# A change to a kernel

A Trainium2 kernel in raw Bass. Each change is traced through the code before it is run; then its result is given, and at the end why.

## The inputs

The reference program's inputs, by name, type and shape:

~~~text
x: float32 [16, 64, 256]
ctx_2048: float32 [16, 64, 256]
mask_BxSxS2_ff0: float32 [16, 64, 64]
g_xattn: float32 [2]
g_ffn: float32 [2]
L0_xattn_Wq: float32 [256, 256]
L0_xattn_bq: float32 [256]
L0_xattn_Wk: float32 [256, 256]
L0_xattn_bk: float32 [256]
L0_xattn_Wv: float32 [256, 256]
L0_xattn_bv: float32 [256]
L0_ffn_w_gate: float32 [1024, 256]
L0_ffn_w_up: float32 [1024, 256]
L0_ffn_w_down: float32 [256, 1024]
L0_ffn_ln_weight: float32 [1024]
L1_xattn_ln_w: float32 [256]
L1_xattn_ln_b: float32 [256]
L1_xattn_wq: float32 [2048, 256]
L1_xattn_wq_scale: float32 []
L1_xattn_q_in_scale: float32 [256]
L1_xattn_wqx: float32 [2048, 256]
L1_xattn_wqx_scale: float32 []
L1_xattn_qx_in_scale: float32 [256]
L1_xattn_wk: float32 [1024, 256]
L1_xattn_wk_scale: float32 []
L1_xattn_k_in_scale: float32 [256]
L1_xattn_wv: float32 [1024, 256]
L1_xattn_wv_scale: float32 []
L1_xattn_v_in_scale: float32 [256]
L1_xattn_w_kv_x: float32 [2048, 256]
L1_xattn_qln_w: float32 [128]
L1_xattn_qln_b: float32 [128]
L1_xattn_kln_w: float32 [128]
L1_xattn_kln_b: float32 [128]
L1_xattn_qxln_w: float32 [128]
L1_xattn_qxln_b: float32 [128]
L1_xattn_kxln_w: float32 [128]
L1_xattn_kxln_b: float32 [128]
L1_xattn_wproj: float32 [256, 4096]
L1_xattn_proj_w_scale: float32 []
L1_xattn_proj_in_scale: float32 []
L1_xattn_proj_smooth: float32 [4096]
L1_ffn_W1: float32 [7, 256, 256]
L1_ffn_Wg: float32 [7, 256, 256]
L1_ffn_W2: float32 [7, 256, 256]
L1_ffn_Ws1: float32 [256, 256]
L1_ffn_Wsg: float32 [256, 256]
L1_ffn_Ws2: float32 [256, 256]
L1_ffn_gate_w: float32 [256, 7]
L1_ffn_gate_b: float32 [7]
L1_ffn_biases: float32 [7]
~~~

## The kernel

This version passes the check below. Parts that the changes do not touch are left out, as marked.

~~~python
from contextlib import ExitStack, contextmanager
import concourse.bass as bass
from concourse import mybir
F32 = mybir.dt.float32
F32R = mybir.dt.float32r
BF16 = mybir.dt.bfloat16
U16 = mybir.dt.uint16
ALU = mybir.AluOpType
ACT = mybir.ActivationFunctionType
AX = mybir.AxisListType
P = 128
BATCH, SEQ, E = 16, 64, 256
TOK = BATCH * SEQ
TILES = TOK // P
KT = E // P
ST = 4
GROUPS = TILES // ST
INNER = 1024
HEADS, KV, D = 16, 8, 128
EXPERTS, TOP_K = 7, 3
MAGIC = 1.5 * 2.0 ** 23
FP8_MAX = 448.0
FP8_LEAST = 1.5 * 2.0 ** -6
FP8_SHIFT = 2.0 ** 20
LN_EPS, RMS_EPS, QUANT_EPS = 1e-5, 1e-6, 1e-5
def bcast(ap, axis, n):
    shape = list(ap.shape)
    shape.insert(axis, n)
    return ap.unsqueeze(axis).broadcast_to(shape)
@contextmanager
def phase_semaphores(nc):
    taken = []
    def take(name):
# ... lines 34 to 38 left out
def flamingo_program(nc, t):
    ctx = ExitStack()
    with ctx:
        def sb(name, shape, dt=F32):
            return ctx.enter_context(nc.sbuf_tensor(name, shape, dt))
# ... lines 44 to 47 left out
            "ones": sb("ones", [P, P]),
            "half": sb("neg_half", [P, 32]),
            "gate": sb("gate", [P, 4]),
            "magic": sb("magic", [P, 1]),
        }
        with ExitStack() as right, ExitStack() as left:
            over_tokens = PassWeights(nc, left, k)
            over_context = PassWeights(nc, left, k, over=over_tokens)
            k["xq"] = right.enter_context(nc.sbuf_tensor("xq_all", [P, 4, KT, TOK], BF16, side="right"))
# ... lines 57 to 68 left out
class LayerNorm:
    def __init__(self, nc, c, take, name, k):
# ... lines 71 to 92 left out
    def on_pool(self, pool, s):
        pool.wait_ge(self.ve_done, s + 1)
        self.nc.gpsimd.tensor_tensor(self.rstd[:], self.ve[:], self.k["half"][:, 0:ST], ALU.pow).then_inc(self.rstd_done, 1)
class PassWeights:
    CH = 512
    NQ, NK = HEADS * D // 512, KV * D // 512
    def __init__(self, nc, c, k, over=None):
        cross = over is not None
        L = "x" if cross else "c"
        def sb(name, shape, dt=F32):
            return c.enter_context(nc.sbuf_tensor(f"{L}_{name}", shape, dt))
        self.nc, self.k, self.cross, self.L = nc, k, cross, L
        if cross:
            self.w_hi, self.w_lo, self.p_hi, self.p_lo = over.w_hi, over.w_lo, over.p_hi, over.p_lo
            self.w_ctx, self.staging = sb("w_ctx", [P, 2 * self.NK, KT, self.CH]), sb("staging", [P, 2 * self.NK, KT * self.CH])
        self.smooth, self.ismooth = sb("smooth", [P, HEADS]), sb("ismooth", [P, HEADS])
        self.insc, self.wsc, self.sc = sb("insc", [P, 3, KT]), sb("wsc", [P, 3]), sb("sc", [P, 3, KT])
        self.lnp, self.pscale, self.coef = sb("lnp", [P, 4]), sb("pscale", [P, 2]), sb("coef", [P, 2])
# ... lines 111 to 118 stand in the diff
                shape = [P, HEADS, E] if name[0] == "p" else [P, 4, KT, self.CH]
                tensor = stack.enter_context(nc.sbuf_tensor(f"{L}_{name}", shape, F32R))
                self.at[name] = nc.sbuf_base - HEADS * E * 4
                return tensor
            self.p_hi, self.p_lo = placed("p_hi", c), placed("p_lo", c)
            kept = placed("q_hi", c), placed("q_lo", c)
            with ExitStack() as given_up:
                passing = [placed(f"kv_{part}", given_up) for part in ("hi", "lo")]
# ... lines 127 to 152 left out
        self.small, self.scales = take(f"{L}_small"), take(f"{L}_scales")
# ... lines 154 to 157 left out
    def slot(self, n):
        kind, i = self.kinds[n]
        return i + {"q": 0, "k": self.NQ, "v": self.NQ + self.NK, "p": 0}[kind]
    def load_small(self, eng, t):
        x_ = "x" if self.cross else ""
        kinds = ("q",) if self.cross else ("q", "k", "v")
# ... lines 164 to 173 left out
    def load(self, sp, t, chunks):
        source = {"q": "L1_wqxT" if self.cross else "L1_wqT", "k": "L1_wkvxT" if self.cross else "L1_wkT", "v": "L1_wvT"}
        half = HEADS * D if self.cross else 0
        for n in chunks:
            kind, i = self.kinds[n]
# ... lines 179 to 201 left out
    def scale(self, dve):
        V = self.nc.vector
# ... lines 204 to 209 left out
        V.tensor_tensor(self.coef[:, 1:2], self.coef[:, 0:1], self.k["gate"][:, 1:2], ALU.mult).then_inc(self.scales, 1)
    def mean(self, dve, n):
        V, s = self.nc.vector, self.sums[:, n % self.STAGES, :]
        self.arrived(dve, n)
        V.tensor_reduce(s, self.stage[n % self.STAGES][:].rearrange("p (h d) -> p h d", d=D), AX.X, ALU.add).then_inc(self.sum_done, 1)
        dve.wait_ge(self.sum_done, self.centred_count(n))
        V.tensor_scalar(s, s, 1.0 / D, None, ALU.mult).then_inc(self.mean_done, 1)
    def low(self, dve, n):
        dve.wait_ge(self.hi_done, self.hi_count(n))
        kind, at = self.kinds[n][0], self.slot(n)
        for c_ in range(KT):
# ... lines 221 to 224 left out
    def high(self, act, n):
        kind, at = self.kinds[n][0], self.slot(n)
        if kind in "qk":
# ... lines 228 to 236 left out
    def centre(self, pool, n):
        pool.wait_ge(self.mean_done, self.centred_count(n))
        heads = self.stage[n % self.STAGES][:].rearrange("p (h d) -> p h d", d=D)
        out = heads if self.split[n] else self.w_ctx[:, self.kinds[n][1]].rearrange("p c (h d) -> p (c h) d", d=D)
        self.nc.gpsimd.tensor_tensor(out, heads, bcast(self.sums[:, n % self.STAGES, :], 2, D), ALU.subtract).then_inc(self.centred, 1)
    def low_output(self, pool, n):
        at = slice(4 * self.kinds[n][1], 4 * self.kinds[n][1] + 4)
        pool.wait_ge(self.hi_done, self.hi_count(n))
        self.nc.gpsimd.tensor_tensor(self.p_lo[:, at, :].rearrange("p h f -> p (h f)"), self.stage[n % self.STAGES][:],
                                     self.p_hi[:, at, :].rearrange("p h f -> p (h f)").bitcast(F32), ALU.subtract).then_inc(self.plo_done, 1)
class Norms:
    def __init__(self, nc, c, take, k):
        def sb(name, shape):
            return c.enter_context(nc.sbuf_tensor("ln_" + name, shape, F32))
# ... lines 251 to 256 left out
    def moments(self, dve, n, twice=False):
        V, u = self.nc.vector, n % 2
# ... lines 259 to 265 left out
        V.tensor_scalar(self.ve[:, u, :], self.mv[:, u, :, 1], times, plus, ALU.mult, ALU.add).then_inc(self.ve_done, 1)
    def apply(self, dve, n, out):
        dve.wait_ge(self.rstd_done, n + 1)
        for j in range(ST):
            self.nc.vector.tensor_scalar(out(j), self.tile(n, j), self.mv[:, n % 2, j, 0:1], self.rstd[:, n % 2, j:j + 1],
                                         ALU.subtract, ALU.mult).then_inc(self.normed, 1)
    def tile(self, n, j):
        return self.k["x"][:, (n % GROUPS) * ST + j, :]
    def on_pool(self, pool, n):
# ... lines 275 to 285 stand in the diff
        self.inverse_done, self.scaled = take("tern_inverse_done"), take("tern_scaled")
        self.clipped, self.rounded = take("tern_clipped"), take("tern_rounded")
    def on_sync(self, sp, t):
        for n, (src, slices) in enumerate((("L0_gateT", KT), ("L0_upT", KT), ("L0_downT", INNER // P))):
            sp.dma_start(self.raw[n][:].rearrange("p (c f) -> p c f", c=slices),
                         t[src].rearrange("(c p) f -> p c f", p=P)).then_inc(self.loaded[n], 16)
    def column_sum(self, act, n):
        act.wait_ge(self.loaded[n], 16)
        self.nc.scalar.activation(self.values[n][:], self.raw[n][:], ACT.Abs, accum_out=self.colsum[:, n:n + 1]).then_inc(self.colsum_done, 1)
    def total(self, pe):
        pe.wait_ge(self.colsum_done, 3)
        self.nc.tensor.matmul(self.wsum[:, 0:3], self.k["ones"][:], self.colsum[:], start=True, stop=True).then_inc(self.wsum_done, 1)
    def means(self, dve):
        dve.wait_ge(self.wsum_done, 1)
        self.nc.vector.tensor_scalar(self.mean[:], self.wsum[:, 0:3], 1.0 / (E * INNER), QUANT_EPS, ALU.mult, ALU.max).then_inc(self.mean_done, 1)
        dve.wait_ge(self.mean_done, 1)
        self.nc.vector.reciprocal(self.inverse[:], self.mean[:]).then_inc(self.inverse_done, 1)
    def scale(self, act, n):
        act.wait_ge(self.inverse_done, 1)
        self.nc.scalar.activation(self.raw[n][:], self.raw[n][:], ACT.Identity, scale=self.inverse[:, n:n + 1],
                                  bias=self.k["magic"][:, 0:1]).then_inc(self.scaled, 1)
    def clip(self, dve, n):
        V = self.nc.vector
        dve.wait_ge(self.scaled, n + 1)
        V.tensor_scalar(self.values[n][:], self.raw[n][:], MAGIC, 1.0, ALU.subtract, ALU.min).then_inc(self.clipped, 1)
        dve.wait_ge(self.clipped, n + 1)
        V.tensor_scalar(self.values[n][:], self.values[n][:], -1.0, None, ALU.max).then_inc(self.rounded, 1)
def front(nc, t, k, weights):
    with phase_semaphores(nc) as take, ExitStack() as c:
        FC = INNER // P
        N = ST * P
        W = 4 * KT
        UNITS = GROUPS * W
        def sb(name, shape, dt=F32):
            return c.enter_context(nc.sbuf_tensor("f_" + name, shape, dt))
# ... lines 321 to 360 stand in the diff
                 "turned", "xnT_done", "qk_done", "qk_kept", "v_done", "v_kept", "sc_done", "masked", "max_done", "sub_done",
                 "exp_done", "sum_done", "rec_done", "rg_done", "pT_turned", "pT_kept", "o_done", "x_done",
# ... lines 363 to 369 stand in the diff
        block = c.enter_context(nc.Block())
        @block.sync
        def _(sp):
            source = t["x"].rearrange("(n p) e -> p n e", p=P)
            sp.dma_start(k["x"][:, 0:ST, :], source[:, 0:ST, :]).then_inc(x_loaded[0], 16)
            for dst, src in ((wq, "L0_WqT"), (wk, "L0_WkT")):
                sp.dma_start(dst[:], t[src].rearrange("(c p) f -> p c f", p=P)).then_inc(q["qk_loaded"], 16)
            for dst, src in ((bq, "L0_bq"), (bk, "L0_bk")):
# ... lines 378 to 390 stand in the diff
                sp.dma_start(dst[:], t[src]).then_inc(q["ln_loaded"], 16)
            for n, src in enumerate(("L1_q_in_scale", "L1_k_in_scale", "L1_v_in_scale", "L1_qx_in_scale")):
                sp.dma_start(ins[:, n * KT:(n + 1) * KT], t[src]).then_inc(q["ln_loaded"], 16)
        @block.gpsimd
        def _(pool):
            G = nc.gpsimd
            def weigh(s, j):
                pool.wait_ge(q["ssq_done"], s * ST + j + 1)
                G.tensor_tensor(h[:, s, j, :], h[:, s, j, :], lnw[:], ALU.mult).then_inc(q["hw_done"], 1)
            def rms(s):
                pool.wait_ge(q["ms_done"], s + 1)
                G.tensor_tensor(r[:, s, :], ms[:, s, :], k["half"][:, 0:ST], ALU.pow).then_inc(q["r_done"], 1)
# ... lines 403 to 409 stand in the diff
            pool.wait_ge(q["consts_made"], 2)
            G.affine_select(out=k["ident"][:], in_=k["ident"][:], compare_op=ALU.not_equal, fill=1.0,
                            base=0, pattern=[[-1, P]], channel_multiplier=1).then_inc(q["consts_made"], 1)
            G.memset(k["ones"][:], 1.0).then_inc(q["consts_made"], 1)
            G.memset(k["magic"][:], MAGIC).then_inc(q["consts_made"], 1)
# ... lines 415 to 451 stand in the diff
                    rows = slice(b * SEQ, (b + 1) * SEQ)
                    V.scalar_tensor_tensor(
                        s_[rows, s], scores_at[rows].rearrange("p (n m) -> p n m", n=ST)[:, :, b * SEQ:(b + 1) * SEQ], E ** -0.5,
                        mask[rows, s * ST:(s + 1) * ST, :], ALU.mult, ALU.add).then_inc(q["masked"], 1)
# ... lines 456 to 458 left out
                V.tensor_tensor(s_[:, s], s_[:, s], bcast(mx[:, s], 2, SEQ), ALU.subtract).then_inc(q["sub_done"], 1)
# ... lines 460 to 468 left out
                V.tensor_scalar(rc[:, s], rc[:, s], k["gate"][:, 0:1], None, ALU.mult).then_inc(q["rg_done"], 1)
# ... lines 470 to 485 left out
            def round_tokens(s):
                dve.wait_ge(q["sx_done"], s + 1)
                for j in range(ST):
                    V.tensor_scalar(xn[:, s, j, :], xn[:, s, j, :], sx[:, s, j:j + 1], MAGIC, ALU.mult, ALU.add).then_inc(q["rnd_done"], 1)
                dve.wait_ge(q["rnd_done"], s * ST + ST)
                V.tensor_scalar(xq[:, s], xn[:, s], MAGIC, None, ALU.subtract).then_inc(q["xq_done"], 1)
            def product_scales(s):
                dve.wait_ge(q["inv_done"], s + 1)
                dve.wait_ge(tern.mean_done, 1)
                V.tensor_scalar(dg[:, s], am[:, s], tern.mean[:, 0:1], None, ALU.mult).then_inc(q["d_done"], 1)
                V.tensor_scalar(du[:, s], am[:, s], tern.mean[:, 1:2], None, ALU.mult).then_inc(q["d_done"], 1)
            def hidden(s, n):
# ... lines 498 to 503 left out
            def hidden_largest(s, j):
                dve.wait_ge(q["hw_done"], s * ST + j + 1)
                V.tensor_reduce(ah[:, s, j:j + 1], h[:, s, j, :], AX.X, ALU.max, apply_absolute_value=True).then_inc(q["ah_done"], 1)
# ... lines 507 to 517 left out
                V.tensor_scalar(od[:, s], hm[:, s], tern.mean[:, 2:3], k["gate"][:, 2:3], ALU.mult, ALU.mult).then_inc(q["hinv_done"], 1)
                dve.wait_ge(q["hinv_done"], s * 2 + 2)
                V.tensor_tensor(hs[:, s], hinv[:, s], r[:, s], ALU.mult).then_inc(q["hs_done"], 1)
            def hidden_integer(s, j):
                i = s * ST + j
                dve.wait_ge(q["hr_done"], i + 1)
                if s > 0:
                    dve.wait_ge(q["hturned"], i + 1 - ST)
                V.tensor_scalar(hq[:, j, :], h[:, s, j, :], MAGIC, None, ALU.subtract).then_inc(q["hq_done"], 1)
            def add_ffn(s):
                for j in range(ST):
                    tile, i = k["x"][:, s * ST + j, :], s * ST + j
                    dve.wait_ge(q["y_done"], i + 1)
                    V.scalar_tensor_tensor(tile, yp[i % 2][:, 0:E], od[:, s, j:j + 1], tile, ALU.mult, ALU.add).then_inc(q["ffn_done"], 1)
                dve.wait_ge(q["ffn_done"], s * ST + ST)
            def round_two(u0):
# ... lines 534 to 569 stand in the diff
            hidden(0, 2)
            largest(1)
            hidden(0, 3)
            token_scales(1)
            hidden(0, 4)
# ... lines 575 to 633 stand in the diff
            A = nc.scalar
            def keep_tokens(s):
                act.wait_ge(q["turned"], s + 1)
                for c_ in range(KT):
                    A.activation(anT[:, s, c_, :], tp[c_][:], ACT.Copy).then_inc(q["xnT_done"], 1)
            def keep_qk(s, n):
                dst, bias = ((qT, bq), (kT, bk))[n]
# ... lines 641 to 650 stand in the diff
                    rows = slice(b * SEQ, (b + 1) * SEQ)
                    A.activation(probs[rows, s, :, b * SEQ:(b + 1) * SEQ], s_[rows, s], ACT.Exp).then_inc(q["exp_done"], 1)
            def keep_probs(s):
                act.wait_ge(q["pT_turned"], s + 1)
                A.activation(pT[:, s], tp[0][:].rearrange("p (n m) -> p n m", n=ST), ACT.Copy).then_inc(q["pT_kept"], 1)
            def keep_integers(s):
                act.wait_ge(q["xturned"], s + 1)
                A.activation(xqT[:, s].rearrange("p c m -> p (c m)"), tpx, ACT.Copy).then_inc(q["xqT_done"], 1)
            def gated(s, n):
# ... lines 660 to 666 left out
            def square(s, j):
                i = s * ST + j
                act.wait_ge(q["h_done"], 2 * i + 2)
                if i > 0:
                    act.wait_ge(q["ssq_done"], i)
                A.activation(junk[:], h[:, s, j, :], ACT.Square, accum_out=ssq[:, s, j:j + 1]).then_inc(q["ssq_done"], 1)
            def round_hidden(s, j):
                act.wait_ge(q["hs_done"], s + 1)
                A.activation(h[:, s, j, :], h[:, s, j, :], ACT.Identity, scale=hs[:, s, j:j + 1], bias=k["magic"][:, 0:1]).then_inc(q["hr_done"], 1)
            def keep_hidden(s, j):
                i = s * ST + j
                act.wait_ge(q["hturned"], i + 1)
                if i >= 2:
                    act.wait_ge(q["y_done"], i - 1)
                A.activation(hT[:, i % 2].rearrange("p c m -> p (c m)"), tph[i % 2], ACT.Copy).then_inc(q["hT_done"], 1)
            def weigh_tokens(s):
# ... lines 683 to 762 stand in the diff
        @block.tensor
        def _(pe):
            T = nc.tensor
            def turn(s):
                if s > 0:
                    pe.wait_ge(q["xnT_done"], s * KT)
                for j in range(ST):
                    pe.wait_ge(ln.normed, s * ST + j + 1)
# ... lines 771 to 773 left out
            def project_qk(s):
                pe.wait_ge(q["xnT_done"], s * KT + KT)
                for n, w in enumerate((wq, wk)):
                    for f in range(KT):
                        if n == 1 or s > 0:
                            pe.wait_ge(q["qk_kept"], s * 4 + n * 2 + f - 1)
                        for c_ in range(KT):
                            last = T.matmul(qk[f][:], w[:, c_, f * P:(f + 1) * P], anT[:, s, c_, :], start=c_ == 0, stop=c_ == KT - 1)
                        last.then_inc(q["qk_done"], 1)
            def project_v(s):
# ... lines 784 to 793 stand in the diff
                pe.wait_ge(q["qk_kept"], s * 4 + 4)
                if s > 0:
                    pe.wait_ge(q["masked"], s * 2)
                for j in range(ST):
                    at = slice(j * P, (j + 1) * P)
                    for c_ in range(KT):
                        last = T.matmul(scores_at[:, at], qT[:, s, c_, at], kT[:, s, c_, at], start=c_ == 0, stop=c_ == KT - 1)
                last.then_inc(q["sc_done"], 1)
            def turn_probs(s):
                pe.wait_ge(q["exp_done"], s * 2 + 2)
                if s == 0:
                    pe.wait_ge(q["xnT_done"], GROUPS * KT)
                else:
                    pe.wait_ge(q["pT_kept"], s)
                for j in range(ST):
                    last = T.transpose(tp[0][:, j * P:(j + 1) * P], probs[:, s, j, :], k["ident"][:])
                last.then_inc(q["pT_turned"], 1)
            def attend(s):
# ... lines 812 to 818 stand in the diff
                pe.wait_ge(q["xq_done"], s + 1)
                if s == 0:
                    pe.wait_ge(q["masked"], GROUPS * 2)
                else:
                    pe.wait_ge(q["xqT_done"], s)
                for j in range(ST):
                    for c_ in range(KT):
                        last = T.transpose(tpx[:, (c_ * ST + j) * P:(c_ * ST + j + 1) * P], xq[:, s, j, c_ * P:(c_ + 1) * P], k["identb"][:])
# ... lines 827 to 854 left out
            def down(s, j):
# ... lines 856 to 865 left out
            def turn_normed(s):
# ... lines 867 to 870 left out
                last.then_inc(q["qturned"], 1)
# ... lines 872 to 875 left out
            turn(1)
            scores(0)
            pe.wait_ge(q["v_loaded"], 48)
            project_v(0)
# ... lines 880 to 887 stand in the diff
            turn_integers(0)
            for n in range(2 * ST):
                gate_up(0, n)
                if n == 5:
# ... lines 892 to 906 left out
def gqa_pass(nc, t, k, weights, following=None):
    cross = weights.cross
    L = "x2" if cross else "c2"
    with phase_semaphores(nc) as take, ExitStack() as c:
        def sb(name, shape, dt=F32):
            return c.enter_context(nc.sbuf_tensor(f"{L}_{name}", shape, dt))
        def ps(name):
            return c.enter_context(nc.psum_tensor(f"{L}_{name}", [P, 512], F32))
        def sem(name):
            return take(f"{L}_{name}")
        CH = 512
        NQ, NK = HEADS * D // CH, KV * D // CH
        NN = NQ + NK
        NC = NN + NK
        NV = 1 if cross else 3
        GH = KV // 2
        w_hi, w_lo, p_hi, p_lo = weights.w_hi, weights.w_lo, weights.p_hi, weights.p_lo
# ... lines 924 to 934 left out
        pT = sb("pT", [P, 2, GH, P])
        yb, kb, big = sb("yb", [P, 2, 2 * CH], BF16), sb("kb", [P, 2, 2 * CH], BF16), sb("big", [P, 2, 2 * CH])
# ... lines 937 to 941 left out
        CHUNKS = (("k", 0), ("q", 0), ("q", 1), ("k", 1), ("q", 2), ("q", 3), ("v", 0), ("v", 1))
        PROJ_BANK = (0, 1, 0, 1, 2, 0, 1, 2)
        OUT_BANK = 2
        TURN_BANK, PROBS_BANK = (0, 0, 1, 1, 0, 1), (1, 0)
# ... lines 946 to 959 left out
        with nc.Block() as block:
# ... lines 961 to 975 left out
            def _(pool):
                G = nc.gpsimd
# ... lines 978 to 1035 left out
                def alone(n, par):
                    def centre(*chunks):
                        for m in chunks if following else ():
                            following.centre(pool, m)
# ... lines 1040 to 1049 left out
            def _(dve):
# ... lines 1051 to 1056 left out
                def scale(n, i, first):
# ... lines 1058 to 1071 left out
                def total(n, h, first):
# ... lines 1073 to 1088 left out
                    V.tensor_scalar(yb[:, h, :], yb[:, h, :], FP8_MAX, -FP8_MAX, ALU.min, ALU.max).then_inc(q["clipped"], 1)
# ... lines 1090 to 1096 left out
                    V.tensor_tensor(big[:, h, :], yb[:, h, :], kb[:, h, :], ALU.add).then_inc(q["big_done"], 1)
# ... lines 1098 to 1100 left out
                    V.scalar_tensor_tensor(tile, proj[OUT_BANK][:, 0:E], coef[:, 1:2], tile, ALU.mult, ALU.add).then_inc(q["x_done"], 1)
# ... lines 1102 to 1151 left out
            def _(act):
                A = nc.scalar
                def square(n, i, first):
                    act.wait_ge(q["qkv_done"], n * NC + i + 1)
                    if not (first and i < 2):
                        act.wait_ge(q["ss_done"], n * NN + i - 1)
                    A.activation(sq[:, i % 2, :], proj[PROJ_BANK[i]][:], ACT.Square).then_inc(q["sq_done"], 1)
                def keep_qk(n, i, par):
                    act.wait_ge(q["turned"], n * NN + i + 1)
                    kind, at = CHUNKS[i]
                    w, at = (0, 4 * at) if kind == "q" else (2, HEADS + 4 * at)
                    A.activation(qkT[:, par, at:at + 4, :], turns[TURN_BANK[i]][:].rearrange("p (h m) -> p h m", h=4), ACT.Identity,
                                 bias=lnp[:, w + 1:w + 2], scale=lnp[:, w:w + 1]).then_inc(q["tev_done"], 1)
                def keep_v(n, i, par):
                    act.wait_ge(q["qkv_done"], n * NC + NN + i + 1)
                    A.activation(v[:, par, i * CH:(i + 1) * CH], proj[PROJ_BANK[NN + i]][:], ACT.Copy).then_inc(q["vev_done"], 1)
                def exponent(n, h):
                    act.wait_ge(q["sub_done"], n * 2 + h + 1)
                    A.activation(ex[:, h, :], ex[:, h, :], ACT.Exp, scale=D ** -0.5).then_inc(q["exp_done"], 1)
# ... lines 1171 to 1225 left out
            def _(pe):
                T = nc.tensor
                def project(n, i, par, first):
# ... lines 1229 to 1244 left out
                    bank = proj[PROJ_BANK[i]][:]
                    kind, at = CHUNKS[i]
                    if kind == "q" or not cross:
                        v_, at = {"q": (0, at), "k": (1, NQ + at), "v": (2, NN + at)}[kind]
# ... lines 1249 to 1257 left out
                def turn(n, i, first):
# ... lines 1259 to 1271 left out
                    bank = turns[TURN_BANK[i]]
# ... lines 1273 to 1278 left out
                def scores(n, h, par, first):
# ... lines 1280 to 1282 left out
                    for g in range(GH):
                        kv = h * GH + g
# ... lines 1285 to 1298 left out
                def attend(n, h, par, first):
# ... lines 1300 to 1303 left out
                    for g in range(GH):
                        kv = h * GH + g
# ... lines 1306 to 1359 left out
def moe(nc, t, k):
    with phase_semaphores(nc) as take, ExitStack() as c:
        def sb(name, shape, dt=F32):
            return c.enter_context(nc.sbuf_tensor("m_" + name, shape, dt))
        def ps(name):
            return c.enter_context(nc.psum_tensor("m_" + name, [P, 512], F32))
        def sem(name):
            return take("m_" + name)
        N, NE, X = ST * P, EXPERTS + 1, EXPERTS
        UNITS = NE * GROUPS
        MATS = (("w1", "L1_W1"), ("wg", "L1_Wg"), ("w2", "L1_W2"))
        raw = sb("raw", [P, 2, len(MATS), KT * E])
# ... lines 1372 to 1381 left out
        silu, h = sb("silu", [P, 2, N]), sb("h", [P, KT, N])
        h_hi, h_lo = sb("h_hi", [P, 2, KT, N], F32R), sb("h_lo", [P, 2, KT, N], F32R)
        ln = LayerNorm(nc, c, take, "m_ln", k)
# ... lines 1385 to 1412 left out
                def load(e, par):
                    for m, (_, src) in enumerate(MATS):
                        flat = t[src].rearrange("x k f -> (x k) f")[bass.ds(e * E, E), :]
                        sp.dma_start(raw[:, par, m, :].rearrange("p (c f) -> p c f", c=KT),
                                     flat.rearrange("(c p) f -> p c f", p=P)).then_inc(raw_loaded[par], 16)
# ... lines 1418 to 1536 left out
                    V.tensor_scalar(sm[:], sm[:], k["gate"][:, 3:4], None, ALU.mult).then_inc(q["wg_done"], 1)
                    dve.wait_ge(q["wg_done"], 1)
                    V.tensor_scalar(we[:, :, 0], k["ones"][:, 0:TILES], k["gate"][:, 3:4], None, ALU.mult).then_inc(q["we_done"], 1)
# ... lines 1540 to 1655 left out
~~~

## The check

Each version is built for the chip and then run in the instruction-level simulator with its race detector on. The run must end, and the outputs must be finite and agree with the reference within bounds. A version can fail by a data race, a semaphore race, a deadlock, NaN or inf, wrong values, a read of memory that it has not written, or a refusal by the build. The simulator fills memory that was never written with NaN and refuses most reads of bytes that still belong to an earlier tile. The race detector takes semaphore waits and drains, with what follows from them, as order. Queue order serves between TensorE's matmuls and transposes, except in the row-tile case below; on another engine it does not order a compute instruction's write after an earlier compute instruction's read, whatever the distance. It also counts as data races, when nothing orders them, two engines on one PSUM bank and 32-partition quadrant, reads included; two matmuls from different row tiles of one tiling mode into one bank and quadrant; and two Pool instructions in which different Q7 cores both read or both write the same 16 partitions, the cores being counted from each operand's start partition. A wait on an engine's compute instruction covers its earlier compute instructions. Most reads of SBUF or PSUM bytes last written under another tensor's name are refused, padding included.

## Change 1, to the kernel above

~~~diff
--- before.py
+++ after.py
@@ -111,8 +111,8 @@
         if cross:
             self.kinds = [("k", 0), ("q", 0), ("q", 1), ("k", 1), ("q", 2), ("q", 3)]
         else:
-            self.kinds = [("q", i) for i in range(self.NQ)] + [("k", i) for i in range(self.NK)]
-        self.kinds += [("p", i) for i in range(4)] + ([] if cross else [("v", i) for i in range(self.NK)])
+            self.kinds = [("q", i) for i in range(self.NQ)]
+        self.kinds += [("p", i) for i in range(4)] + ([] if cross else [(kind, i) for kind in "kv" for i in range(self.NK)])
         if not cross:
             self.at = {}
             def placed(name, stack):
@@ -275,11 +275,10 @@
         pool.wait_ge(self.ve_done, n + 1)
         self.nc.gpsimd.tensor_tensor(self.rstd[:, n % 2, :], self.ve[:, n % 2, :], self.k["half"][:, 0:ST], ALU.pow).then_inc(self.rstd_done, 1)
 class Ternary:
-    def __init__(self, nc, c, take, k, raw, wsum):
+    def __init__(self, nc, c, take, k, values, raw, wsum):
         def sb(name, shape, dt=F32):
             return c.enter_context(nc.sbuf_tensor("tern_" + name, shape, dt))
-        self.nc, self.k, self.raw, self.wsum = nc, k, raw, wsum
-        self.values = [sb(n, [P, KT * INNER], BF16) for n in ("gate", "up", "down")]
+        self.nc, self.k, self.values, self.raw, self.wsum = nc, k, values, raw, wsum
         self.colsum, self.mean, self.inverse = sb("colsum", [P, 3]), sb("mean", [P, 3]), sb("inverse", [P, 3])
         self.loaded = [take(f"tern_loaded{n}") for n in range(3)]
         self.colsum_done, self.wsum_done, self.mean_done = take("tern_colsum_done"), take("tern_wsum_done"), take("tern_mean_done")
@@ -321,40 +320,48 @@
         def over(name, shape, at, dt=F32):
             return nc.alloc_sbuf_tensor_at("f_" + name, shape, dt, offset=at)
         KB = 1024
+        at = {}
+        def placed(name, shape, dt=F32):
+            tensor, words = sb(name, shape, dt), 1
+            for n in shape[1:]:
+                words *= n
+            at[name] = nc.sbuf_base - words * (4 if dt == F32 else 2)
+            return tensor
         lnw = sb("lnw", [P, INNER])
+        values = [placed("values", [P, KT * INNER], BF16)] + [sb(f"values{n}", [P, KT * INNER], BF16) for n in (1, 2)]
         xn = sb("xn", [P, GROUPS, ST, E])
-        xq, xqT = sb("xq", [P, GROUPS, ST, E], BF16), sb("xqT", [P, GROUPS, KT, N], BF16)
-        h = sb("h", [P, GROUPS, ST, INNER])
-        h_at = nc.sbuf_base - 32 * KB
-        silu = sb("silu", [P, 2, 512])
+        xq, xqT = sb("xq", [P, GROUPS, ST, E], BF16), placed("xqT", [P, GROUPS, KT, N], BF16)
+        h = placed("h", [P, GROUPS, ST, INNER])
+        silu = placed("silu", [P, 2, 512])
         junk = sb("junk", [P, INNER], BF16)
-        hq, hT = sb("hq", [P, ST, INNER], BF16), sb("hT", [P, 2, FC, P], BF16)
+        hq, hT = placed("hq", [P, ST, INNER], BF16), placed("hT", [P, 2, FC, P], BF16)
         gate_raw, bq, bk = sb("gate_raw", [P, 4]), sb("bq", [P, KT]), sb("bk", [P, KT])
         mx, sm, rc = sb("mx", [P, GROUPS, ST]), sb("sm", [P, GROUPS, ST]), sb("rc", [P, GROUPS, ST])
         am, sx, dg, du = (sb(n, [P, GROUPS, ST]) for n in ("am", "sx", "dg", "du"))
         ssq, ms, r, ah, hm, hinv, hs, od = (sb(n, [P, GROUPS, ST]) for n in ("ssq", "ms", "r", "ah", "hm", "hinv", "hs", "od"))
         lw, lb, ins, inv = sb("lw", [P, KT]), sb("lb", [P, KT]), sb("ins", [P, W]), sb("inv", [P, W])
         inv_shifted = sb("inv_shifted", [P, W])
-        q_at, kv_at, p_at, xq_at = weights.at["q_hi"], weights.at["kv_hi"], weights.at["p_hi"], k["xq_at"]
-        an, anT = over("an", [P, GROUPS, ST, E], q_at), over("anT", [P, GROUPS, KT, N], q_at + 8 * KB)
-        qT, kT = over("qT", [P, GROUPS, KT, N], kv_at), over("kT", [P, GROUPS, KT, N], kv_at + 8 * KB)
-        v = over("v", [P, GROUPS, ST, E], p_at)
-        probs, pT = over("probs", [P, GROUPS, ST, P], p_at + 8 * KB), over("pT", [P, GROUPS, ST, P], p_at + 12 * KB)
+        kv_at, xq_at = weights.at["kv_hi"], k["xq_at"]
+        an, anT = over("an", [P, GROUPS, ST, E], kv_at), over("anT", [P, GROUPS, KT, N], kv_at + 8 * KB)
+        qT, kT = over("qT", [P, GROUPS, KT, N], at["hq"]), over("kT", [P, GROUPS, KT, N], at["h"] + 24 * KB)
+        v = [over("v0", [P, ST, E], at["hT"]), over("v1", [P, ST, E], at["xqT"])]
+        pT = over("pT", [P, GROUPS, ST, P], at["silu"])
         wq, wk, wv = (over(n, [P, KT, E], xq_at + 2 * KB * i) for i, n in enumerate(("wq", "wk", "wv")))
         mask, s_ = over("mask", [P, TILES, SEQ], xq_at + 6 * KB), over("s", [P, GROUPS, ST, SEQ], xq_at + 8 * KB)
-        bv = over("bv", [P, E], xq_at + 10 * KB)
-        raw = [over(f"raw{n}", [P, KT * INNER], h_at + 8 * KB * n) for n in range(3)]
+        bv, probs = over("bv", [P, E], xq_at + 10 * KB), over("probs", [P, GROUPS, ST, P], xq_at + 12 * KB)
+        raw = [over(f"raw{n}", [P, KT * INNER], at["h"] + 8 * KB * n) for n in range(3)]
+        RING = 8
+        yb, kb = over("yb", [P, RING, N], at["h"], BF16), over("kb", [P, RING, N], at["h"] + 8 * KB, BF16)
+        big = over("big", [P, 4, N], at["values"])
+        lnT = [over("lnT0", [P, KT, N], at["xqT"]), over("lnT1", [P, KT, N], at["silu"])]
         qn = xn
-        yb, kb = over("yb", [P, 4, N], h_at, BF16), over("kb", [P, 4, N], h_at + 4 * KB, BF16)
-        big = over("big", [P, 4, N], h_at + 8 * KB)
-        lnT = over("lnT", [P, GROUPS, KT, N], h_at + 16 * KB)
         bank = [c.enter_context(nc.psum_tensor(f"f_bank{i}", [P, 512], F32)) for i in range(8)]
         tp, qk, vo, scores_at = bank[0:2], bank[2:4], bank[4:6], bank[6]
         gp, up, yp = bank[2:4], bank[4:6], bank[0:2]
         tpx, tph = bank[6][:].bitcast(BF16), [bank[6][:].bitcast(BF16), bank[7][:].bitcast(BF16)]
         tq = [bank[2:4], bank[4:6]]
         ln = Norms(nc, c, take, k)
-        tern = Ternary(nc, c, take, k, raw, bank[7])
+        tern = Ternary(nc, c, take, k, values, raw, bank[7])
         wg, wu = (w[:].rearrange("p (c f) -> p c f", c=KT) for w in tern.values[:2])
         wd = tern.values[2][:].rearrange("p (c f) -> p c f", c=FC)
         names = ("consts_made", "x_loaded0", "x_loaded1", "qk_loaded", "v_loaded", "gate_loaded", "gate_made", "lnw_loaded", "ln_loaded",
@@ -363,7 +370,7 @@
                  "am_done", "inv_done", "sx_done", "d_done", "rnd_done", "xq_done", "xturned", "xqT_done", "gu_done", "silu_done",
                  "h_done", "ssq_done", "hw_done", "ah_done", "ms_done", "r_done", "hm_done", "hinv_done", "hs_done",
                  "hr_done", "hq_done", "hturned", "hT_done", "y_done", "ffn_done",
-                 "ins_done", "qturned", "lnT_done", "over_done", "clipped", "big_done", "token_done")
+                 "ins_done", "qturned", "lnT_done", "over_done", "clipped", "big_done", "token_done", "token_kept")
         q = {n: take("f_" + n) for n in names}
         x_loaded = [q["x_loaded0"], q["x_loaded1"]]
         weights.begin(c, take)
@@ -378,13 +385,13 @@
                 sp.dma_start(dst[:], t[src]).then_inc(q["qk_loaded"], 16)
             sp.dma_start(k["x"][:, ST:TILES, :], source[:, ST:TILES, :]).then_inc(x_loaded[1], 16)
             sp.dma_start(wv[:], t["L0_WvT"].rearrange("(c p) f -> p c f", p=P)).then_inc(q["v_loaded"], 16)
-            sp.dma_start(bv[0:1, :], t["L0_bv"].rearrange("(o n) -> o n", o=1)).then_inc(q["v_loaded"], 16)
+            sp.dma_start(bv[:], t["L0_bv"].rearrange("(o n) -> o n", o=1).broadcast_to([P, E])).then_inc(q["v_loaded"], 16)
             sp.dma_start(mask[:], t["mask"].rearrange("(n p) s -> p n s", p=P)).then_inc(q["v_loaded"], 16)
             for n, src in enumerate(("g_xattn", "g_ffn")):
                 sp.dma_start(gate_raw[:, 2 * n:2 * n + 2], t[src].rearrange("(o n) -> o n", o=1).broadcast_to([P, 2])).then_inc(q["gate_loaded"], 16)
+            weights.load(sp, t, range(4))
             tern.on_sync(sp, t)
             weights.load_small(sp, t)
-            weights.load(sp, t, range(4))
             sp.dma_start(lnw[:], t["L0_lnw"].rearrange("(o n) -> o n", o=1).broadcast_to([P, INNER])).then_inc(q["lnw_loaded"], 16)
             weights.load(sp, t, range(4, len(weights.kinds)))
             for dst, src in ((lw, "L1_ln_w"), (lb, "L1_ln_b")):
@@ -403,7 +410,7 @@
             def subtract(u):
                 s, w = u // W, u % W
                 pool.wait_ge(q["big_done"], u + 1)
-                G.tensor_tensor(k["xq"][:, w // KT, w % KT, s * N:(s + 1) * N], big[:, u % 4, :], kb[:, u % 4, :],
+                G.tensor_tensor(k["xq"][:, w // KT, w % KT, s * N:(s + 1) * N], big[:, u % 4, :], kb[:, u % RING, :],
                                 ALU.subtract).then_inc(q["token_done"], 1)
             G.memset(k["half"][:], -0.5).then_inc(q["consts_made"], 1)
             G.memset(k["ident"][:], 0.0).then_inc(q["consts_made"], 1)
@@ -415,37 +422,38 @@
             G.memset(probs[:], 0.0).then_inc(q["consts_made"], 1)
             pool.wait_ge(q["consts_made"], 3)
             G.tensor_copy(k["identb"][:], k["ident"][:]).then_inc(q["consts_made"], 1)
+            ln.on_pool(pool, 0)
+            ln.on_pool(pool, 1)
             for n in range(4):
-                ln.on_pool(pool, n)
+                weights.centre(pool, n)
+            ln.on_pool(pool, 2)
+            weights.centre(pool, 8)
+            weights.low_output(pool, 4)
+            weights.low_output(pool, 5)
+            ln.on_pool(pool, 3)
+            weights.centre(pool, 9)
+            weights.low_output(pool, 6)
+            weights.low_output(pool, 7)
             pool.wait_ge(q["lnw_loaded"], 16)
-            weigh(0, 0)
-            weights.centre(pool, 0)
-            weigh(0, 1)
-            weights.centre(pool, 1)
-            weigh(0, 2)
-            weigh(0, 3)
+            for j in range(ST):
+                weigh(0, j)
             rms(0)
-            weights.centre(pool, 2)
-            weigh(1, 0)
-            weights.centre(pool, 3)
-            for j in range(1, ST):
+            for j in range(ST):
                 weigh(1, j)
             rms(1)
-            weights.centre(pool, 4)
-            weights.centre(pool, 5)
             ln.on_pool(pool, 4)
-            weights.low_output(pool, 6)
-            weights.low_output(pool, 7)
             subtract(0)
-            subtract(1)
             ln.on_pool(pool, 5)
-            weights.low_output(pool, 8)
-            weights.low_output(pool, 9)
-            for u in range(2, UNITS):
+            for u in range(2, UNITS, 2):
                 subtract(u)
         @block.vector
         def _(dve):
             V = nc.vector
+            def keep_values(s):
+                for f in range(2):
+                    dve.wait_ge(q["v_done"], s * 2 + f + 1)
+                    V.tensor_tensor(v[s][:, 2 * f:2 * f + 2, :], vo[f][:].rearrange("p (n e) -> p n e", n=2),
+                                    bcast(bv[:], 1, 2), ALU.add).then_inc(q["v_kept"], 1)
             def less_max(s):
                 dve.wait_ge(q["sc_done"], s + 1)
                 for b in range(2):
@@ -534,36 +542,52 @@
                 two = (u0, u0 + 1)
                 for u in two:
                     dve.wait_ge(q["over_done"], 2 * u + 2)
-                    V.tensor_scalar(yb[:, u % 4, :], yb[:, u % 4, :], FP8_MAX, -FP8_MAX, ALU.min, ALU.max).then_inc(q["clipped"], 1)
-                    V.tensor_scalar(kb[:, u % 4, :], kb[:, u % 4, :], FP8_MAX * FP8_SHIFT, FP8_LEAST * FP8_SHIFT,
+                    V.tensor_scalar(yb[:, u % RING, :], yb[:, u % RING, :], FP8_MAX, -FP8_MAX, ALU.min, ALU.max).then_inc(q["clipped"], 1)
+                    V.tensor_scalar(kb[:, u % RING, :], kb[:, u % RING, :], FP8_MAX * FP8_SHIFT, FP8_LEAST * FP8_SHIFT,
                                     ALU.min, ALU.max).then_inc(q["clipped"], 1)
                 for u in two:
                     dve.wait_ge(q["clipped"], 2 * u + 2)
-                    V.tensor_tensor(big[:, u % 4, :], yb[:, u % 4, :], kb[:, u % 4, :], ALU.add).then_inc(q["big_done"], 1)
+                    if u % 2 == 0 and u >= 4:
+                        dve.wait_ge(q["token_done"], u // 2 - 1)
+                    V.tensor_tensor(big[:, u % 4, :], yb[:, u % RING, :], kb[:, u % RING, :], ALU.add).then_inc(q["big_done"], 1)
+                s, w = two[1] // W, two[1] % W
+                dve.wait_ge(q["big_done"], u0 + 2)
+                V.tensor_tensor(k["xq"][:, w // KT, w % KT, s * N:(s + 1) * N], big[:, two[1] % 4, :], kb[:, two[1] % RING, :],
+                                ALU.subtract).then_inc(q["token_kept"], 1)
             dve.wait_ge(x_loaded[0], 16)
             ln.moments(dve, 0)
             ln.apply(dve, 0, lambda j: an[:, 0, j, :])
             dve.wait_ge(x_loaded[1], 16)
             ln.moments(dve, 1)
             ln.apply(dve, 1, lambda j: an[:, 1, j, :])
+            for n in range(4):
+                weights.mean(dve, n)
             dve.wait_ge(q["v_loaded"], 48)
             less_max(0)
+            dve.wait_ge(q["gate_made"], 1)
+            weights.scale(dve)
+            weights.low(dve, 0)
+            keep_values(0)
             divide(0)
+            weights.low(dve, 1)
+            weights.mean(dve, 8)
             add_attention(0)
             ln.moments(dve, 2)
-            weights.scale(dve)
+            weights.low(dve, 2)
             ln.apply(dve, 2, lambda j: xn[:, 0, j, :])
             largest(0)
             token_scales(0)
+            tern.means(dve)
+            round_tokens(0)
+            product_scales(0)
             less_max(1)
-            round_tokens(0)
-            tern.means(dve)
-            product_scales(0)
+            keep_values(1)
+            tern.clip(dve, 0)
             divide(1)
-            tern.clip(dve, 0)
             tern.clip(dve, 1)
             add_attention(1)
             ln.moments(dve, 3)
+            weights.low(dve, 3)
             hidden(0, 0)
             hidden(0, 1)
             ln.apply(dve, 3, lambda j: xn[:, 1, j, :])
@@ -575,59 +599,55 @@
             round_tokens(1)
             product_scales(1)
             hidden(0, 5)
+            weights.mean(dve, 9)
+            hidden(0, 6)
             tern.clip(dve, 2)
-            hidden(0, 6)
-            weights.mean(dve, 0)
             hidden(0, 7)
-            weights.mean(dve, 1)
+            hidden_largest(0, 0)
             hidden(1, 0)
-            weights.mean(dve, 2)
+            hidden_largest(0, 1)
             hidden(1, 1)
             mean_square(0)
-            hidden_largest(0, 0)
             hidden(1, 2)
-            weights.mean(dve, 3)
+            hidden_largest(0, 2)
             hidden(1, 3)
-            hidden_largest(0, 1)
-            hidden(1, 4)
-            weights.low(dve, 0)
-            hidden(1, 5)
-            hidden_largest(0, 2)
-            hidden(1, 6)
-            weights.low(dve, 1)
-            hidden(1, 7)
             hidden_largest(0, 3)
             hidden_scales(0)
-            weights.mean(dve, 4)
+            hidden(1, 4)
+            hidden_integer(0, 0)
+            hidden(1, 5)
+            hidden_integer(0, 1)
+            hidden(1, 6)
+            hidden_integer(0, 2)
+            hidden(1, 7)
+            hidden_integer(0, 3)
+            hidden_largest(1, 0)
+            hidden_largest(1, 1)
             mean_square(1)
-            for j in range(ST):
-                hidden_integer(0, j)
-                hidden_largest(1, j)
+            hidden_largest(1, 2)
+            add_ffn(0)
+            hidden_largest(1, 3)
             hidden_scales(1)
-            weights.mean(dve, 5)
-            weights.low(dve, 2)
-            add_ffn(0)
             ln.moments(dve, 4, twice=True)
             hidden_integer(1, 0)
+            hidden_integer(1, 1)
             dve.wait_ge(q["ln_loaded"], 96)
             V.reciprocal(inv[:], ins[:]).then_inc(q["ins_done"], 1)
             ln.apply(dve, 4, lambda j: qn[:, 0, j, :])
             dve.wait_ge(q["ins_done"], 1)
             V.tensor_scalar(inv_shifted[:], inv[:], FP8_SHIFT, None, ALU.mult).then_inc(q["ins_done"], 1)
-            for j in range(1, ST):
-                hidden_integer(1, j)
-            weights.low(dve, 3)
+            hidden_integer(1, 2)
+            hidden_integer(1, 3)
+            weights.low(dve, 8)
+            weights.low(dve, 9)
             round_two(0)
             add_ffn(1)
             ln.moments(dve, 5, twice=True)
-            weights.low(dve, 4)
+            round_two(2)
             ln.apply(dve, 5, lambda j: qn[:, 1, j, :])
-            weights.low(dve, 5)
-            round_two(2)
             weights.low(dve, 10)
-            round_two(4)
             weights.low(dve, 11)
-            for u in range(6, UNITS, 2):
+            for u in range(4, UNITS, 2):
                 round_two(u)
         @block.scalar
         def _(act):
@@ -641,10 +661,6 @@
                 for f in range(KT):
                     act.wait_ge(q["qk_done"], s * 4 + n * 2 + f + 1)
                     A.activation(dst[:, s, f, :], qk[f][:], ACT.Identity, bias=bias[:, f:f + 1]).then_inc(q["qk_kept"], 1)
-            def keep_v(s):
-                for f in range(2):
-                    act.wait_ge(q["v_done"], s * 2 + f + 1)
-                    A.activation(v[:, s, 2 * f:2 * f + 2, :].rearrange("p n e -> p (n e)"), vo[f][:], ACT.Copy).then_inc(q["v_kept"], 1)
             def exponent(s):
                 act.wait_ge(q["sub_done"], s + 1)
                 for b in range(2):
@@ -683,80 +699,86 @@
                 act.wait_ge(q["ln_loaded"], 96)
                 act.wait_ge(q["qturned"], s + 1)
                 for c_ in range(KT):
-                    A.activation(lnT[:, s, c_, :], tq[s][c_][:], ACT.Identity, bias=lb[:, c_:c_ + 1],
+                    A.activation(lnT[s][:, c_, :], tq[s][c_][:], ACT.Identity, bias=lb[:, c_:c_ + 1],
                                  scale=lw[:, c_:c_ + 1]).then_inc(q["lnT_done"], 1)
             def over_scale(u):
                 s, w = u // W, u % W
                 act.wait_ge(q["ins_done"], 2)
                 act.wait_ge(q["lnT_done"], s * KT + w % KT + 1)
-                if u >= 4:
-                    act.wait_ge(q["big_done"], u - 3)
-                A.activation(yb[:, u % 4, :], lnT[:, s, w % KT, :], ACT.Copy, scale=inv[:, w:w + 1]).then_inc(q["over_done"], 1)
-                if u >= 4:
-                    act.wait_ge(q["token_done"], u - 3)
-                A.activation(kb[:, u % 4, :], lnT[:, s, w % KT, :], ACT.Abs, scale=inv_shifted[:, w:w + 1]).then_inc(q["over_done"], 1)
-            act.wait_ge(q["gate_loaded"], 32)
-            A.activation(k["gate"][:], gate_raw[:], ACT.Tanh).then_inc(q["gate_made"], 1)
+                if u >= RING:
+                    act.wait_ge(q["big_done"], u - RING + 1)
+                    if u % 2 == 0:
+                        act.wait_ge(q["token_done"], (u - RING) // 2 + 1)
+                    else:
+                        act.wait_ge(q["token_kept"], (u - RING) // 2 + 1)
+                A.activation(yb[:, u % RING, :], lnT[s][:, w % KT, :], ACT.Copy, scale=inv[:, w:w + 1]).then_inc(q["over_done"], 1)
+                A.activation(kb[:, u % RING, :], lnT[s][:, w % KT, :], ACT.Abs, scale=inv_shifted[:, w:w + 1]).then_inc(q["over_done"], 1)
             act.wait_ge(q["consts_made"], 7)
             keep_tokens(0)
             act.wait_ge(q["qk_loaded"], 64)
             keep_qk(0, 0)
             keep_qk(0, 1)
+            act.wait_ge(q["gate_loaded"], 32)
+            A.activation(k["gate"][:], gate_raw[:], ACT.Tanh).then_inc(q["gate_made"], 1)
             keep_tokens(1)
+            exponent(0)
+            act.wait_ge(weights.scales, 4)
+            weights.high(act, 0)
             tern.column_sum(act, 0)
-            exponent(0)
-            keep_v(0)
             keep_probs(0)
+            weights.high(act, 1)
             tern.column_sum(act, 1)
             keep_qk(1, 0)
             tern.column_sum(act, 2)
             keep_qk(1, 1)
+            weights.high(act, 2)
+            tern.scale(act, 0)
             exponent(1)
-            keep_v(1)
-            tern.scale(act, 0)
+            tern.scale(act, 1)
             keep_probs(1)
-            tern.scale(act, 1)
             keep_integers(0)
+            for n in range(3, 6):
+                weights.high(act, n)
             for n in range(2 * ST):
                 gated(0, n)
                 if n == 0:
                     tern.scale(act, 2)
+                if n in (1, 2):
+                    weights.high(act, n + 5)
                 if n % 2 == 1 and n > 1:
                     square(0, n // 2 - 1)
-            keep_integers(1)
+                if n == 6:
+                    keep_integers(1)
+            square(0, ST - 1)
             gated(1, 0)
-            square(0, ST - 1)
-            act.wait_ge(weights.scales, 4)
-            act.wait_ge(q["x_done"], GROUPS * ST)
-            for n in range(1, 2 * ST):
-                gated(1, n)
-                if n == 1:
-                    weights.high(act, 0)
-                if n == 3:
-                    weights.high(act, 1)
-                if n % 2 == 1 and n > 1:
-                    square(1, n // 2 - 1)
-            square(1, ST - 1)
-            weights.high(act, 2)
+            gated(1, 1)
+            weights.high(act, 8)
+            gated(1, 2)
+            gated(1, 3)
+            square(1, 0)
+            gated(1, 4)
+            round_hidden(0, 0)
+            gated(1, 5)
+            square(1, 1)
+            round_hidden(0, 1)
+            gated(1, 6)
+            round_hidden(0, 2)
+            gated(1, 7)
+            square(1, 2)
+            round_hidden(0, 3)
+            square(1, 3)
             for j in range(ST):
-                round_hidden(0, j)
-                if j > 0:
-                    keep_hidden(0, j - 1)
-            keep_hidden(0, ST - 1)
-            weights.high(act, 3)
+                keep_hidden(0, j)
+            for n in range(9, 12):
+                weights.high(act, n)
             for j in range(ST):
                 round_hidden(1, j)
-            weights.high(act, 4)
             weigh_tokens(0)
             for j in range(ST):
                 keep_hidden(1, j)
                 over_scale(j)
-            for n in range(5, 10):
-                weights.high(act, n)
             for u in range(4, W):
                 over_scale(u)
-            for n in range(10, 12):
-                weights.high(act, n)
             weigh_tokens(1)
             for u in range(W, UNITS):
                 over_scale(u)
@@ -784,10 +806,9 @@
                 for j in range(ST):
                     if s > 0 and j % 2 == 0:
                         pe.wait_ge(q["x_done"], (s - 1) * ST + j + 2)
-                    out = vo[j // 2][:, (j % 2) * E:(j % 2 + 1) * E]
                     for c_ in range(KT):
-                        T.matmul(out, anT[:, s, c_, j * P:(j + 1) * P], wv[:, c_, :], start=c_ == 0, stop=False)
-                    last = T.matmul(out, k["ones"][0:1, :], bv[0:1, :], start=False, stop=True)
+                        last = T.matmul(vo[j // 2][:, (j % 2) * E:(j % 2 + 1) * E], anT[:, s, c_, j * P:(j + 1) * P], wv[:, c_, :],
+                                        start=c_ == 0, stop=c_ == KT - 1)
                     if j % 2 == 1:
                         last.then_inc(q["v_done"], 1)
             def scores(s):
@@ -812,7 +833,7 @@
                 pe.wait_ge(q["pT_kept"], s + 1)
                 pe.wait_ge(q["v_kept"], s * 2 + 2)
                 for j in range(ST):
-                    last = T.matmul(vo[j // 2][:, (j % 2) * E:(j % 2 + 1) * E], pT[:, s, j, :], v[:, s, j, :], start=True, stop=True)
+                    last = T.matmul(vo[j // 2][:, (j % 2) * E:(j % 2 + 1) * E], pT[:, s, j, :], v[s][:, j, :], start=True, stop=True)
                     if j % 2 == 1:
                         last.then_inc(q["o_done"], 1)
             def turn_integers(s):
@@ -880,8 +901,8 @@
             turn_probs(0)
             attend(0)
             project_qk(1)
+            tern.total(pe)
             scores(1)
-            tern.total(pe)
             project_v(1)
             turn_probs(1)
             attend(1)
~~~

### Trace

1. Hunks in order.
 - `kinds`: the `over_tokens` pass becomes q0-3, p 4-7, k 8-9, v 10-11.
 - `Ternary` receives `values`.
 - Overlays move: an/anT onto kv_hi, qT onto hq, kT onto h+24K, v0 onto hT, v1 and lnT0 onto xqT, pT and lnT1 onto silu, probs onto xq+12K, yb/kb (ring 8) onto h, big onto values.
 - `token_kept` is added.
 - SP: `bv` is broadcast to all rows, and chunks 0-3 load earlier.
 - Pool, DVE and ACT are reordered. DVE takes `keep_values` and the odd subtracts.
 - ACT loses `keep_v` and the wait `x_done` before `high`.
 - PE: the bias matmul is gone, and `total` precedes `scores(1)`.

2. Sizes.
 - h is 2·4·1024·4 = 32K. raw takes 0-24K and kT 24-32K; yb takes 8·512·2 = 8K at 0 and kb 8K at 8K.
 - big is 4·512·4 = 8K, which is values[0] and values[1] at 4K each, allocated consecutively. values[2], read by `down`, lies beyond it.
 - hq is 8K and qT 8K. hT, xqT and silu are 4K each, as are v0, v1, lnT0, lnT1 and pT.
 - kv_hi is 16K, with an 8K and anT 8K.
 - xq_all is 16K: wq/wk/wv 0-6, mask 6-8, s 8-10, bv 10-11, probs 12-16.
 - `placed` reads `nc.sbuf_base` just after its own allocation, so every `at` is exact. The persistent total is unchanged, since values only move.

3. Early overlays against later owners.
 - v1 and xqT: `keep_integers(0)` waits `xturned`, raised by PE after attend(1). TensorE matmuls complete in order by the Trainium skill's TensorE page, so v1 has been read.
 - pT and silu: `gated(0,0)` follows a later PE product, after attend(1).
 - qT and kT: DVE passed `sc_done` in less_max(1) before hidden(1,·) and before hidden_integer.
 - an/anT and high(8): ACT has passed gated(1,1), whose matmuls follow project_v(1). This replaces the removed `x_done` wait. high(0..7) write q_hi and p_hi, which nothing overlays now.

4. Late overlays.
 - big over gate and up values: DVE has consumed the last gate/up products in hidden(1,7) before round_two(0).
 - lnT0 over xqT: ACT has done gated(1,7).
 - lnT1 over silu: weigh_tokens(1) waits `qturned` 2, behind normalisation issued by DVE after hidden(1,7).
 - yb/kb over h[0]: keep_hidden(0,3) waited `hturned` 4, behind `hq_done` 4, so every h[0] read is finished.
 - raw2 over h[1]: clip(2) waits `clipped` 3 before hidden(1,0).

5. Ring counts, 16 units.
 - over_scale(8) waits big_done 1 and token_done 1. over_scale(9) waits big_done 2 and token_kept 1. over_scale(15) waits big_done 8 and token_kept 4. Each names unit u-8.
 - big at u=4 waits token_done 1 (unit 0); at u=14 it waits 6 (unit 10).
 - Pool runs 0, 2, ..., 14, giving eight increments.

6. Does DVE's big[5] overwrite race the DVE read by the subtract of unit 1? No wait names `token_kept` on DVE. However, round 4's clips are issued after that subtract, and `wait_ge(q["clipped"], 2 * u + 2)` precedes the write. A wait on a clip covers earlier DVE instructions. Closed. The odd subtract itself waits `big_done` u0+2.

7. `keep_values`. It reads banks 4 and 5 after each bank's own `v_done`. Shapes are [P,2,256] against bcast [P,2,256], with one PSUM input. attend waits `v_kept` 2s+2. With two groups per bank, the second start clears bits only after the first group is complete.

8. Does mean(8), before low(2), starve for a stage? SP loads in order, and `STAGES` is in unprinted lines. In the passing code DVE waits `ln_loaded` 96 before low(3), and those loads follow chunk 11. If chunk 11 needed chunk 3's stage, that version would hang. So chunk 11 reuses at most chunk 2, meaning at least nine stages. Chunk 8 then reuses none, and chunk 9 needs at most chunk 0, whose low(0) is already past. Pool's centre(8) before low_output(4) is safe for the same reason.

9. Counts by `hi_count` and `centred_count` are in unprinted lines. Call orders agree with ascending n: high 0-11, mean and centre 0-3,8,9, low 0-3,8-11. A function counting q/k kinds gives 5 and 6 for chunks 8 and 9. The printed lines do not settle its form.

10. Progress, first part.
 - ACT's tanh comes after keep_qk(0,1) and unblocks DVE's scale. high(0) needs scales 4 and centre(0), whose mean(0) is before less_max(0).
 - DVE low(0) then reaches keep_values(0) and divide(0). high(1) follows keep_probs(0), then low(1).
 - PE total needs column_sum(2), placed before keep_qk(1,1). high(2) follows, then low(2), means, scale(0), less_max(1), exponent(1), scale(1).
 - keep_integers(0) needs xq_done 1, reached before. high(3) then frees low(3).

11. Progress, second part.
 - Pool's low_output(7) needs high(7) in gated turn 2. Then weigh(0,j) needs square(0,3), before gated(1,0). hidden_scales(0) precedes hidden(1,4), and ACT's round_hidden(0,0) follows gated(1,4). hidden_integer(0,0) follows hidden(1,4), so neither queue waits behind the other.
 - square(1,2) wants h_done 14, from hidden(1,5). hidden_largest(1,2) needs square(1,2) only.
 - add_ffn(0) needs keep_hidden(0,j), after square(1,3). round_two(0) needs over_scale 0 and 1, after keep_hidden(1,1). keep_hidden(1,3) needs y_done 6, which needs no ffn of group 1. In `over_scale`, units 4-7 carry no ring wait.

12. Weighing. No printed line gives a race, stale name or cycle. The riskiest new access is the odd-unit reuse of big and kb, closed by the `clipped` wait and by `token_kept`. The residual doubt is the unprinted counting helpers with the reordered kinds. The forecast is a pass.

Verdict before the run: it passes the check (chance of passing: 77 in 100).

### Result

The version passed the check. It also gave the right result on a Trainium2 chip.

## Why change 1 passed

A near version failed with a data race:

~~~text
RaceCondition: Single-core race (core 0)
READ(gate) without proper synchronization with prior op WRITE(gate) which is Activation instruction #7, but this READ is only synchronized with Activation instructions through #6.
Prior Instruction I-713 : ACT Activation wait:S[f_gate_loaded]>=32 out=[dt.float32@gate_set:[[4, 128], [1, 4]]] in=[dt.float32@f_gate_raw_set:[[4, 128], [1, 4]], 0, 1, 0] func=ActivationFunctionType.Tanh  update:S[f_gate_made]++1
Current Instruction I-281 : DVE TensorTensor wait:S[c_scales]>=5 out=[dt.float32@c_coef_set+1:[[2, 128], [1, 1]]] in=[dt.float32@c_coef_set:[[2, 128], [1, 1]], dt.float32@gate_set+1:[[4, 128], [1, 1]]] op=AluOpType.mult  update:S[c_scales]++1
~~~

From that version to this one:

~~~diff
--- before.py
+++ after.py
@@ -443,8 +443,7 @@
             rms(1)
             ln.on_pool(pool, 4)
-            for u in range(0, W, 2):
-                subtract(u)
+            subtract(0)
             ln.on_pool(pool, 5)
-            for u in range(W, UNITS, 2):
+            for u in range(2, UNITS, 2):
                 subtract(u)
         @block.vector
@@ -566,4 +565,5 @@
             dve.wait_ge(q["v_loaded"], 48)
             less_max(0)
+            dve.wait_ge(q["gate_made"], 1)
             weights.scale(dve)
             weights.low(dve, 0)
~~~

The place easiest to break is DVE's first read of the gate. `weights.scale(dve)` ends by multiplying with `self.k["gate"][:, 1:2]`. The change moves that call up to just after `less_max(0)`, and moves ACT's `ACT.Tanh` into `k["gate"]` down behind `keep_tokens(0)` and both `keep_qk(0, ...)`.

Those calls are 2 + 2 + 2 = 6 Activation instructions, so tanh is the seventh. `less_max(0)` waits `sc_done`. Behind it stands PE's `qk_kept` wait for 4, which covers ACT through #6 and no further. The line that adds #7 is `dve.wait_ge(q["gate_made"], 1)`.

The near version lacks it. Its message names this pair: the tanh writing `gate`, and the DVE TensorTensor reading `gate_set+1`, "only synchronized with Activation instructions through #6". That instruction's own `c_scales` wait orders only `coef`.

In the older kernel tanh was ACT's first instruction, so the chain through `qk_kept` already covered it, and `scale` ran later still. The rule comes from the check: only semaphore waits and drains, with what follows from them, order two engines, and a wait on an engine's compute instruction covers its earlier compute instructions.

The trace in hindsight. The forecast was right, but no step tests the access that the near run shows as fragile. Step 10 says tanh "unblocks DVE's scale", which is true, yet it treats the wait as progress only and never asks whether it orders the `gate` read. Step 12 names the odd-unit ring reuse as riskiest instead.

Step 11 errs twice. "weigh(0,j) needs square(0,3)": the wait is `ssq_done` j + 1, so only j = 3 needs it. "hidden_largest(1,2) needs square(1,2) only": it waits `hw_done` 7 from `weigh(1,2)`, which also stands behind `rms(0)` and its `ms_done` wait.

Steps 8 and 9 leaned on left-out stage and count helpers. The pass settles both doubts for the simulator, and the chip run gave right results.

To carry over. When a change delays a producer on one engine and advances its reader on another, count which producer instruction the reader's existing waits cover, and check that a wait reaches the moved write.
